# A change to a kernel

A Trainium2 kernel in Tile for eight cores. Each change is traced through the code before it is run; then its result is given, and at the end why.

## The inputs

From the reference program:

~~~python
kernel_name = 'mk_cond_resid_d1_seqx_r2_696c7f'
~~~

The reference program's inputs, by name, type and shape, before any split over the cores:

~~~text
x: bfloat16 [4, 1024, 512]
cond_256: bfloat16 [4, 128]
L0_cond_Wq: bfloat16 [512, 512]
L0_cond_Wk: bfloat16 [512, 512]
L0_cond_Wv: bfloat16 [512, 512]
L0_cond_Wo: bfloat16 [512, 512]
L0_cond_g1w: bfloat16 [512, 128]
L0_cond_g1b: bfloat16 [512]
L0_cond_b1w: bfloat16 [512, 128]
L0_cond_b1b: bfloat16 [512]
L0_cond_g2w: bfloat16 [512, 128]
L0_cond_g2b: bfloat16 [512]
L0_cond_b2w: bfloat16 [512, 128]
L0_cond_b2b: bfloat16 [512]
L0_cond_gate_w: bfloat16 [2048, 512]
L0_cond_hid_w: bfloat16 [2048, 512]
L0_cond_out_w: bfloat16 [512, 2048]
~~~

## The kernel

This version passes the check below.

~~~python
from contextlib import ExitStack
from itertools import chain
import concourse.bass as bass
from concourse import mybir
from concourse.libnrt import (
    PhysicalAddress,
    get_dma_mask_from_physical,
    logical_to_physical_core_id,
)
from concourse.masks import make_identity
from concourse.kernels.custom_comms.operand import DstId, remote_transfer
BF = mybir.dt.bfloat16
F32 = mybir.dt.float32
ALU = mybir.AluOpType
ACTF = mybir.ActivationFunctionType
ET = mybir.EngineType
P = 128
SC = 32.0 ** -0.5
EPS = 1e-6
REC_LO, REC_HI = 1e-18, 1e18
I32 = mybir.dt.int32
SLOTS = (0, 1, 4, 5, 2, 3, 6, 7)
def input_shard_spec():
    eight = ("core_a", "core_b", "hbm")
    return {
        "x": (("core_a", "core_b"), None, None),
        "cond_256": (("core_a", "core_b"), None),
        "L0_cond_Wq": ("hbm", None),
        "L0_cond_Wk": ("hbm", None),
        "L0_cond_Wv": ("hbm", None),
        "L0_cond_gate_w": (eight, None),
        "L0_cond_hid_w": (eight, None),
        "L0_cond_out_w": (None, eight),
    }
def phys(arm, rank):
    base = arm.logical - arm.logical % 8
    return logical_to_physical_core_id(base + rank, arm.node_id_4, trn_type="TRN2")
def route(arm, rank):
    dst = phys(arm, rank)
    return PhysicalAddress.from_phys(dst, node_id=arm.node_id_4), get_dma_mask_from_physical(arm.pa.phys, dst)
def kernel(tc, ins, outs):
    nc = tc.nc
    W = {k[len("L0_cond_"):]: v for k, v in ins.items() if k.startswith("L0_cond_")}
    x, cond = ins["x"], ins["cond_256"]
    orow = outs[0][:, :, :].rearrange("b (h q) d -> (b h) q d", h=2)
    with ExitStack() as stack:
        stack.enter_context(tc.manual_schedule(engines={ET.PE, ET.Activation, ET.DVE, ET.Pool}))
        cp = stack.enter_context(tc.sbuf_pool(name="const", bufs=1))
        wp = stack.enter_context(tc.sbuf_pool(name="work", bufs=2))
        fb = stack.enter_context(tc.sbuf_pool(name="fb", bufs=1))
        early_ctx = tc.sbuf_pool(name="early", bufs=1)
        ep = early_ctx.__enter__()
        pre_ctx = tc.psum_pool(name="pre", bufs=7)
        pp = pre_ctx.__enter__()
        every = cp.tile([P, 8, 3072], BF, name="every")
        PIECES = [(0, 2, 0, 512), (2, 1, 0, 512), (3, 1, 0, 256), (3, 1, 256, 512)]
        gats = {pc: cp.tile([P, 8, pc[1], pc[3] - pc[2]], BF, name=f"gat{i}") for i, pc in enumerate(PIECES)}
        ofull = [cp.tile([P, 2, 2, 256], BF, name=f"ofull{b}") for b in range(2)]
        mine = ep.tile([P, 3072], BF, name="mine")
        xs = ep.tile([P, 8, 512], BF, name="xs")
        gw = cp.tile([P, 4, 4, P], BF, name="gw")
        gb = cp.tile([P, 4, 4], BF, name="gb")
        tcol = cp.tile([P, 1], BF, name="tcol")
        wq = ep.tile([P, 2, 512], BF, name="wq")
        wk = ep.tile([P, 2, 512], BF, name="wk")
        wv = ep.tile([P, 2, 512], BF, name="wv")
        wg = ep.tile([P, 2, 512], BF, name="wg")
        wh = ep.tile([P, 2, 512], BF, name="wh")
        wd = ep.tile([P, 4, 256], BF, name="wd")
        wo = cp.tile([P, 4, 512], BF, name="wo")
        xo = cp.tile([P, 4, 512], BF, name="xo")
        ld = nc.sync.dma_start
        def xload(a):
            ld(out=xs[:, a:a + 2, :], in_=x[0, a * P:(a + 2) * P, :].rearrange("(t p) d -> p t d", p=P))
        def condload(i, n):
            ld(out=gw[:, i], in_=W[n + "w"].rearrange("(p c) t -> p c t", p=P))
            ld(out=gb[:, i], in_=W[n + "b"].rearrange("(p c) -> p c", p=P))
        def wload(t, n):
            ld(out=t[:], in_=W[n].rearrange("(a p) d -> p a d", p=P))
        xload(0)
        xload(4)
        ld(out=tcol[:], in_=cond[0, :].rearrange("(p o) -> p o", o=1))
        condload(0, "g1")
        condload(1, "b1")
        wload(wk, "Wk")
        wload(wq, "Wq")
        xload(2)
        xload(6)
        wload(wv, "Wv")
        wload(wg, "gate_w")
        wload(wh, "hid_w")
        wload(wd, "out_w")
        wload(wo, "Wo")
        condload(2, "g2")
        condload(3, "b2")
        pid = nc.sync.partition_id()
        own0 = nc.sync.snap((pid % 2) * 512)
        ld(out=xo[:], in_=x[0, bass.ds(own0, 512), :].rearrange("(t p) d -> p t d", p=P))
        ident = cp.tile([P, P], BF, name="ident")
        nhalf = cp.tile([P, 8], F32, name="nhalf")
        warm = cp.tile([P, 1], F32, name="warm")
        hot = cp.tile([P, 512], BF, name="hot")
        nc.vector.memset(hot[:], 0.0)
        vv = cp.tile([P, 8, 8, 33], BF, name="vv")
        nc.vector.memset(warm[:], 0.0)
        nc.scalar.activation(warm[:], warm[:], ACTF.Exp)
        nc.gpsimd.memset(nhalf[:], -0.5)
        make_identity(nc, ident[:])
        nc.gpsimd.memset(vv[:, :, :, 32:33], 1.0)
        ms = cp.tile([P, 8], F32, name="ms")
        rs = cp.tile([P, 8], F32, name="rs")
        xr = ep.tile([P, 8, 512], BF, name="xr")
        xnT = ep.tile([P, 4, 1024], BF, name="xnT")
        gbv = cp.tile([P, 4, 4], F32, name="gbv")
        gT = [cp.tile([P, 8, P], BF, name=f"gT{i}") for i in range(2)]
        wqT = ep.tile([P, 4, 256], BF, name="wqT")
        wkT = ep.tile([P, 4, 256], BF, name="wkT")
        wvT = ep.tile([P, 4, 256], BF, name="wvT")
        woT = cp.tile([P, 4, 512], BF, name="woT")
        qT = cp.tile([P, 2, 1024], BF, name="qT")
        kT = cp.tile([P, 2, 1024], BF, name="kT")
        def rms(ssq, rstd, n):
            v = wp.tile([P, 8], F32, name="rmsv")
            nc.vector.tensor_scalar(v[:, :n], ssq, 1.0 / 512, EPS, ALU.mult, ALU.add)
            nc.gpsimd.tensor_tensor(rstd, v[:, :n], nhalf[:, :n], ALU.pow)
        def sumsq(a):
            junk = wp.tile([P, 512], BF, name="junk")
            nc.scalar.activation(junk[:], xs[:, a], ACTF.Square, accum_out=ms[:, a:a + 1])
            junk = wp.tile([P, 512], BF, name="junkv")
            nc.vector.tensor_tensor_reduce(junk[:], xs[:, a + 1], xs[:, a + 1], 1.0, 0.0, ALU.mult, ALU.add, ms[:, a + 1:a + 2])
            rms(ms[:, a:a + 2], rs[:, a:a + 2], 2)
        def rescale(a):
            for t in (a, a + 1):
                nc.vector.tensor_scalar(xr[:, t], xs[:, t], rs[:, t:t + 1], None, ALU.mult)
        def copy(eng, dst, src):
            (nc.vector.tensor_copy if eng == "v" else nc.scalar.copy)(dst, src)
        def wtrans_group(pool, tag, dst, src, na, b0, per, eng, stride=False):
            pt = pool.tile([P, per, na * P], BF, name=tag)
            for b in range(per):
                for a in range(na):
                    s = src[:, a, b0 + b::4] if stride else src[:, a, (b0 + b) * P:(b0 + b + 1) * P]
                    nc.tensor.transpose(pt[:, b, a * P:(a + 1) * P], s, ident[:])
            copy(eng, dst[:, b0:b0 + per, :], pt[:])
        def cond_trans(pool, tag, i0, eng):
            pt = pool.tile([P, 8, P], BF, name=tag)
            for i in range(2):
                for c in range(4):
                    nc.tensor.transpose(pt[:, i * 4 + c], gw[:, i0 + i, c], ident[:])
            copy(eng, gT[i0 // 2][:], pt[:])
        def cond_mm(pool, tag, i0):
            pv = pool.tile([P, 8], F32, name=tag)
            for j in range(8):
                nc.tensor.matmul(pv[:, j:j + 1], gT[i0 // 2][:, j], tcol[:], start=j == 0, stop=True, skip_group_check=True)
            nc.vector.tensor_tensor(gbv[:, i0:i0 + 2].rearrange("p i c -> p (i c)"), pv[:],
                                    gb[:, i0:i0 + 2].rearrange("p i c -> p (i c)"), ALU.add)
        def affine(c, hb, src, eng):
            dst = xnT[:, c, hb * 512:(hb + 1) * 512]
            if eng == "a":
                nc.scalar.activation(dst, src, ACTF.Identity, bias=gbv[:, 1, c:c + 1], scale=gbv[:, 0, c:c + 1])
            else:
                nc.vector.tensor_scalar(dst, src, gbv[:, 0, c:c + 1], gbv[:, 1, c:c + 1], ALU.mult, ALU.add)
        def proj_mm(ps, w, quad, tb_, c):
            nc.tensor.matmul(ps[:], w[:, c, quad * P:(quad + 1) * P], xnT[:, c, tb_ * 512:(tb_ + 1) * 512], start=c == 0, stop=c == 3)
        def proj(dst, w, quad, tb_, key):
            ps = psm.tile([P, 512], F32, name="mm")
            for c in range(4):
                proj_mm(ps, w, quad, tb_, c)
            nc.vector.tensor_copy(dst[:, quad, tb_ * 512:(tb_ + 1) * 512], ps[:])
            done.add((key, quad, tb_))
            yield 1060
        def vproj(s):
            ps = psm.tile([P, 2, 256], F32, name="mm")
            for i in range(2):
                for c in range(4):
                    nc.tensor.matmul(ps[:, i], xnT[:, c, (s + i) * P:(s + i + 1) * P], wvT[:, c, :], start=c == 0, stop=c == 3)
            nc.vector.tensor_copy(vv[:, s:s + 2, :, 0:32], ps[:].rearrange("p s (h d) -> p s h d", h=8))
            done.update({("v", s), ("v", s + 1)})
            yield 1060
        def run(g):
            for _ in g:
                pass
        done = set()
        hpt = pp.tile([P, 512], F32, name="heat", bufs=1)
        def heat(n):
            for _ in range(n):
                nc.tensor.matmul(hpt[:], hot[:, 0:P], hot[:], start=True, stop=True)
        heat(10)
        sumsq(0)
        sumsq(4)
        rescale(0)
        rescale(4)
        pts = [pp.tile([P, 512], BF, name="pre") for c in range(4)]
        def xt(hs):
            for c in range(4):
                for s in (2 * hs, 2 * hs + 1):
                    nc.tensor.transpose(pts[c][:, s * P:(s + 1) * P], xr[:, SLOTS[s], c::4], ident[:])
        cond_trans(pp, "pre", 0, "a")
        xt(0)
        wtrans_group(pp, "pre", wkT, wk, 2, 0, 4, "a", True)
        xt(1)
        cond_mm(pp, "pre", 0)
        wtrans_group(pp, "pre", wqT, wq, 2, 0, 4, "a", True)
        for c in range(4):
            affine(c, 0, pts[c][:], "v")
        def sq_act(a):
            junk = wp.tile([P, 512], BF, name="junk")
            nc.scalar.activation(junk[:], xs[:, a], ACTF.Square, accum_out=ms[:, a:a + 1])
        def sq_dve(a):
            junk = wp.tile([P, 512], BF, name="junkv")
            nc.vector.tensor_tensor_reduce(junk[:], xs[:, a], xs[:, a], 1.0, 0.0, ALU.mult, ALU.add, ms[:, a:a + 1])
        sq_act(2)
        sq_act(6)
        sq_act(7)
        sq_dve(3)
        rms(ms[:, 2:4], rs[:, 2:4], 2)
        heat(2)
        psk = pp.tile([P, 512], F32, name="pre")
        for c in range(4):
            proj_mm(psk, wkT, 0, 0, c)
            if c < 3:
                heat(1)
        copy("v", kT[:, 0, 0:512], psk[:])
        psq = pp.tile([P, 512], F32, name="pre")
        for c in range(4):
            proj_mm(psq, wqT, 0, 0, c)
        copy("a", qT[:, 0, 0:512], psq[:])
        rms(ms[:, 6:8], rs[:, 6:8], 2)
        rescale(2)
        wtrans_group(pp, "pre", wvT, wv, 2, 0, 4, "v", True)
        rescale(6)
        heat(2)
        done.update({("k", 0, 0), ("q", 0, 0)})
        for gt in gats.values():
            nc.gpsimd.memzero(gt[:])
        pre_ctx.__exit__(None, None, None)
        pss = stack.enter_context(tc.psum_pool(name="ps_s", bufs=2, reuse_waits="tile"))
        psa = stack.enter_context(tc.psum_pool(name="ps_acc", bufs=2, reuse_waits="tile"))
        psm = stack.enter_context(tc.psum_pool(name="ps_mm", bufs=2, reuse_waits="tile"))
        cc = stack.enter_context(tc.collective(
            replica_groups=[list(range(8))],
            shared_outs=[every[:], ofull[0][:], ofull[1][:]] + [gt[:] for gt in gats.values()], sems=7))
        state = {}
        def filler_a():
            pt = [psm.tile([P, 2, 512], BF, name="mm") for _ in range(2)]
            for hc in range(2):
                for c in (2 * hc, 2 * hc + 1):
                    for s in range(4):
                        nc.tensor.transpose(pt[hc][:, c % 2, s * P:(s + 1) * P], xr[:, SLOTS[4 + s], c::4], ident[:])
                for c in (2 * hc, 2 * hc + 1):
                    affine(c, 1, pt[hc][:, c % 2], "v")
                yield 560
            yield from vproj(0)
            yield from proj(kT, wkT, 0, 1, "k")
            yield from vproj(2)
            mv = mine[:].rearrange("p (w k h) -> p w k h", w=3, k=4)
            for dst, src in ((mv[:, 0], wg), (mv[:, 1], wh)):
                wtrans_group(psm, "mm", dst, src, 2, 0, 4, "v", True)
                yield 560
            wtrans_group(psm, "mm", mine[:, 2048:3072].rearrange("p (k h) -> p k h", k=2), wd, 4, 0, 2, "v")
            yield 560
            done.add("mine")
            state["inc"] = cc.remote_dma_broadcast_einops(every[:], mine[:], remote_sem=cc.sems[0], repeat="R p f -> S p R f")
            yield from vproj(4)
            yield from proj(kT, wkT, 1, 0, "k")
            yield from proj(qT, wqT, 1, 0, "q")
            yield from vproj(6)
            yield from proj(kT, wkT, 1, 1, "k")
            for quad in range(2):
                yield from proj(qT, wqT, quad, 1, "q")
            done.add("early")
            for b0 in (0, 2):
                wtrans_group(psm, "mm", woT, wo, 4, b0, 2, "v")
                yield 560
            cond_trans(psm, "mm", 2, "v")
            yield 560
            cond_mm(psm, "mm", 2)
            yield 100
        ob = [cp.tile([P, 4, 256], BF, name=f"ob{b}") for b in range(2)]
        recs = [cp.tile([P, 4, 8], F32, name=f"recs{b}") for b in range(2)]
        cnt = cp.tile([P, 2], BF, name="cnt")
        ones = cp.tile([P, 1], BF, name="ones")
        nc.gpsimd.memset(ones[:], 1.0)
        flag = cp.tile([1, 2], I32, name="flag")
        ms2 = cp.tile([P, 4], F32, name="ms2")
        rs2 = cp.tile([P, 4], F32, name="rs2")
        class Fill:
            def __init__(self):
                self.q = []
                self.debt = 0.0
            def one(self):
                try:
                    return next(self.q[0])
                except StopIteration:
                    self.q.pop(0)
                    return 0
            def step(self, ns):
                self.debt += ns
                while self.q and self.debt > 0:
                    self.debt -= abs(self.one())
                if not self.q:
                    self.debt = 0.0
            def until(self, key):
                while key not in done:
                    self.debt -= self.one()
            def drain(self):
                while self.q:
                    self.one()
        fill = Fill()
        units = [(b, (2 * q, 2 * q + 1), m) for b in range(2) for q in range(2) for m in range(8)]
        Sx, accs = {}, {}
        def emit_qk(u):
            b, ps, m = u
            quad = ps[0] // 2
            fill.until(("q", quad, b))
            fill.until(("k", quad, m // 4))
            S = [pss.tile([P, 2, 512], F32, name="S") for _ in ps]
            for n, p in enumerate(ps):
                for i in range(2):
                    h = 2 * p + i
                    r = slice(32 * (h % 4), 32 * (h % 4) + 32)
                    nc.tensor.matmul(S[n][:, i], kT[r, quad, m * P:(m + 1) * P], qT[r, quad, b * 512:(b + 1) * 512], start=True, stop=True)
            for n, p in enumerate(ps):
                pT = wp.tile([P, 2, 512], BF, name="pT", bufs=8)
                nc.scalar.activation(pT[:], S[n][:], ACTF.Exp, scale=SC)
                Sx[b, p, m] = pT
        def emit_pv(u):
            b, ps, m = u
            fill.until(("v", m))
            for p in ps:
                if m == 0:
                    accs[b, p] = psa.tile([P, 8, 33], F32, name="acc")
                acc = accs[b, p]
                pT = Sx.pop((b, p, m))
                for i in range(2):
                    for t in range(4):
                        k = i * 4 + t
                        nc.tensor.matmul(acc[:, k], pT[:, i, t * P:(t + 1) * P], vv[:, m, 2 * p + i], start=(m == 0 and k == 0), stop=m == 7, skip_group_check=True)
                if m == 7:
                    rec = recs[b][:, p]
                    nc.vector.reciprocal(rec, acc[:, :, 32])
                    dst = ob[b][:, :, p * 64:(p + 1) * 64].rearrange("p t (i d) -> p i t d", i=2)
                    nc.vector.tensor_tensor(
                        dst, acc[:, :, 0:32].rearrange("p (i t) d -> p i t d", i=2),
                        rec.rearrange("p (i t) -> p i t", i=2).unsqueeze(3).to_broadcast([P, 2, 4, 32]), ALU.mult)
        qF = qT[:].rearrange("p a l -> p (a l)")
        kF = kT[:].rearrange("p a l -> p (a l)")
        vF = vv[:].rearrange("p m h d -> p (m h d)")
        oF = [o[:].rearrange("p t d -> p (t d)") for o in ob]
        GENG = mybir.ALL_ENGINES
        def guard_count(b):
            t = wp.tile([P, 32], F32, name="gt")
            r = recs[b][:].rearrange("p a k -> p (a k)")
            nc.vector.tensor_scalar(t[:], r, REC_LO, None, ALU.is_ge)
            nc.vector.scalar_tensor_tensor(t[:], r, REC_HI, t[:], ALU.is_le, ALU.mult, accum_out=cnt[:, b:b + 1])
        def guard_flag(b):
            ps = psm.tile([1, 1], F32, name="mm")
            nc.tensor.matmul(ps[:], cnt[:, b:b + 1], ones[:], start=True, stop=True)
            nc.vector.tensor_copy(flag[:, b:b + 1], ps[:])
        def guard(b):
            v = nc.values_load(flag[:, b:b + 1], engines=GENG, min_val=0, max_val=4096)
            with tc.If(v < 4096, preferred_fallthrough_block=False):
                with tc.For_i(0, 2) as quad:
                    with tc.For_i(0, 4) as t:
                        for j in range(4):
                            r = slice(32 * j, 32 * j + 32)
                            kz = fb.tile([P, 1024], BF, name="kz")
                            nc.vector.memset(kz[:], 0.0)
                            nc.vector.tensor_copy(kz[r, :], kF[r, bass.ds(quad * 1024, 1024)])
                            mx = fb.tile([P, 8], F32, name="fmx")
                            pT = fb.tile([P, 2, 512], BF, name="fp")
                            S = [psm.tile([P, 512], F32, name="mm") for _ in range(2)]
                            for i in range(2):
                                nc.tensor.matmul(S[i][:], qF[:, bass.ds(quad * 1024 + t * P + b * 512, P)],
                                                 kz[:, i * 512:(i + 1) * 512], start=True, stop=True)
                                nc.vector.reduce_max(mx[:, i:i + 1], S[i][:], axis=mybir.AxisListType.X)
                            nc.vector.tensor_tensor(mx[:, 2:3], mx[:, 0:1], mx[:, 1:2], ALU.max)
                            nc.vector.tensor_scalar(mx[:, 3:4], mx[:, 2:3], -SC, None, ALU.mult)
                            for i in range(2):
                                nc.scalar.activation(pT[:, i], S[i][:], ACTF.Exp, bias=mx[:, 3:4], scale=SC, accum_out=mx[:, 4 + i:5 + i])
                            nc.vector.tensor_tensor(mx[:, 6:7], mx[:, 4:5], mx[:, 5:6], ALU.add)
                            nc.vector.reciprocal(mx[:, 7:8], mx[:, 6:7])
                            pt = psm.tile([P, 8, P], BF, name="mm")
                            for m in range(8):
                                nc.tensor.transpose(pt[:, m], pT[:, m // 4, (m % 4) * P:(m % 4 + 1) * P], ident[:])
                            pn = fb.tile([P, 2, 512], BF, name="fn")
                            nc.vector.tensor_copy(pn[:].rearrange("p i q -> p (i q)"), pt[:].rearrange("p m q -> p (m q)"))
                            po = psm.tile([P, 32], F32, name="mm")
                            for m in range(8):
                                nc.tensor.matmul(po[:], pn[:, m // 4, (m % 4) * P:(m % 4 + 1) * P],
                                                 vF[:, bass.ds(quad * 132 + m * 264 + j * 33, 32)], start=m == 0, stop=m == 7)
                            nc.vector.tensor_scalar(oF[b][:, bass.ds(t * 256 + quad * P + j * 32, 32)], po[:], mx[:, 7:8], None, ALU.mult)
        def exchange(b):
            for arm in tc.SwitchCoreId([ET.Pool], n=256):
                s = arm.logical % 2
                tr = []
                for d in range(2):
                    pa, mask = route(arm, arm.logical % 8 - s + d)
                    tr.append(remote_transfer(
                        dst_ids=[DstId(rid=pa.rid, pnc=pa.pnc)], dma_engine_mask=mask & (0xFF00 if d else 0xFF),
                        remote_sem=cc.sems[1 + b].sem, src=ob[b][:, 2 * d:2 * d + 2, :], dst=ofull[b][:, s]))
                cc.remote_dma_fused(tr)
        late = {}
        def mlp(b, ghpool, ghname, wide):
            lp = late["lp"]
            x1, xx = late["x1"], late["xx"]
            yield -3500
            cc.wait_inc(cc.sems[1 + b], 16, acquire=[ofull[b][:]])
            oT = lp.tile([P, 4, 256], BF, name="oT")
            pt = psm.tile([P, 4, 256], BF, name="mm")
            for c in range(4):
                for t in range(2):
                    nc.tensor.transpose(pt[:, c, t * P:(t + 1) * P], ofull[b][:, c // 2, t, (c % 2) * P:(c % 2 + 1) * P], ident[:])
            nc.vector.tensor_copy(oT[:], pt[:])
            yield 560
            yield -900
            xr2 = lp.tile([P, 2, 512], BF, name="xr2")
            for t in range(2):
                ps = psm.tile([P, 512], F32, name="mm")
                for c in range(4):
                    nc.tensor.matmul(ps[:], oT[:, c, t * P:(t + 1) * P], woT[:, c, :], start=c == 0, stop=c == 3)
                g = 2 * b + t
                nc.vector.tensor_tensor(x1[:, g], ps[:], xo[:, g], ALU.add)
                junk = lp.tile([P, 512], BF, name="junk2")
                if wide:
                    nc.scalar.activation(junk[:], x1[:, g], ACTF.Square, accum_out=ms2[:, g:g + 1])
                else:
                    nc.vector.tensor_tensor_reduce(junk[:], x1[:, g], x1[:, g], 1.0, 0.0, ALU.mult, ALU.add, ms2[:, g:g + 1])
                yield 1060
            rms(ms2[:, 2 * b:2 * b + 2], rs2[:, 2 * b:2 * b + 2], 2)
            for t in range(2):
                g = 2 * b + t
                nc.gpsimd.tensor_tensor(xx[:, g], x1[:, g], xo[:, g], ALU.add)
            for t in range(2):
                g = 2 * b + t
                nc.vector.tensor_scalar(xr2[:, t], x1[:, g], rs2[:, g:g + 1], None, ALU.mult)
            yield -3500
            x2T = lp.tile([P, 4, 256], BF, name="x2T")
            pt = psm.tile([P, 4, 256], BF, name="mm")
            for c in range(4):
                for t in range(2):
                    nc.tensor.transpose(pt[:, c, t * P:(t + 1) * P], xr2[:, t, c::4], ident[:])
            for c in range(4):
                nc.vector.tensor_scalar(x2T[:, c], pt[:, c], gbv[:, 2, c:c + 1], gbv[:, 3, c:c + 1], ALU.mult, ALU.add)
            yield 560
            yield -900
            h = lp.tile([P, 16, 256], BF, name="h")
            if b == 0:
                cc.wait_inc(cc.sems[0], state["inc"], acquire=[every[:]])
            h0 = 0
            while h0 < 16:
                n = 2 if "attn" in done and h0 % 2 == 0 else 1
                gh = (pss if "attn" in done else psm).tile([P, 2, n, 256], F32, name="S" if "attn" in done else "mm")
                for wi in range(2):
                    for q in range(n):
                        r, o = (h0 + q) // 2, ((h0 + q) % 2) * P
                        for k in range(4):
                            f = wi * 1024 + k * 256 + o
                            nc.tensor.matmul(gh[:, wi, q], every[:, r, f:f + P], x2T[:, k], start=k == 0, stop=k == 3)
                th = lp.tile([P, n, 256], BF, name="th", bufs=3)
                nc.scalar.activation(th[:], gh[:, 0], ACTF.Tanh, scale=0.5)
                t1 = lp.tile([P, n, 256], F32, name="t1", bufs=3)
                nc.vector.scalar_tensor_tensor(t1[:], th[:], 1.0, gh[:, 0], ALU.add, ALU.mult)
                nc.vector.scalar_tensor_tensor(h[:, h0:h0 + n], t1[:], 0.5, gh[:, 1], ALU.mult, ALU.mult)
                h0 += n
                yield 1070 * n
            done.add(("h", b))
            res = lp.tile([P, 2, 512], BF, name="res")
            pieces = [(0, 0, 512), (1, 0, 256), (1, 256, 512)] if wide else [(0, 0, 512), (1, 0, 512)]
            for t, c0, c1 in pieces:
                ps = psm.tile([P, 512], F32, name="mm")
                for hc in range(16):
                    r, o = hc // 2, 2048 + (hc % 2) * 512
                    nc.tensor.matmul(ps[:, c0:c1], h[:, hc, t * P:(t + 1) * P], every[:, r, o + c0:o + c1], start=hc == 0, stop=hc == 15)
                    yield 0.52 * (c1 - c0)
                nc.vector.tensor_tensor(res[:, t, c0:c1], ps[:, c0:c1], xx[:, 2 * b + t, c0:c1], ALU.add)
                if wide:
                    sem = cc.sems[4 + t + (c0 > 0)]
                    send(2 * b + t, 1, c0, c1, res[:, t:t + 1, c0:c1], sem)
                    recv(2 * b + t, 1, c0, c1, sem)
            if not wide:
                send(0, 2, 0, 512, res[:], cc.sems[3])
        stores = []
        def store(dst, src):
            st = nc.sync.dma_start(out=dst, in_=src)
            for other in stores:
                tc.declare_no_dep(st.ins, other.ins, reason="output stores are disjoint")
            stores.append(st)
        def send(g, n, c0, c1, src, sem):
            for arm in tc.SwitchCoreId([ET.Pool], n=256):
                rank = arm.logical % 8
                if rank:
                    pa, mask = route(arm, 0)
                    cc.remote_dma(gats[g, n, c0, c1][:, rank], src, remote_sem=sem, pid=pa.pnc, routing_id=pa.rid, dma_engine_mask=mask)
            store(orow[0, g * P:(g + n) * P, c0:c1].rearrange("(t p) d -> p t d", p=P), src)
        def recv(g, n, c0, c1, sem):
            for arm in tc.SwitchCoreId([ET.Pool], n=256):
                if arm.logical % 8 == 0:
                    tot = sum(bin(get_dma_mask_from_physical(phys(arm, r), arm.pa.phys)).count("1") for r in range(1, 8))
                    cc.wait_inc(sem, tot, acquire=[gats[g, n, c0, c1][:]])
            for t in range(n):
                store(orow[1:8, (g + t) * P:(g + t + 1) * P, c0:c1].rearrange("r p d -> p r d"), gats[g, n, c0, c1][:, 1:8, t])
        def late_recv():
            recv(0, 2, 0, 512, cc.sems[3])
            yield 0
        LAG = 4
        fill.q.append(filler_a())
        nq = npv = 0
        issued = consumed = clock = 0
        for i in range(len(units) + LAG):
            if i < len(units):
                clock += len(units[i][1])
            else:
                clock += 1
            while nq < len(units) and issued + len(units[nq][1]) <= clock + 1:
                u = units[nq]
                if u == (1, (0, 1), 0):
                    fill.until("early")
                    early_ctx.__exit__(None, None, None)
                    late["lp"] = lp = stack.enter_context(tc.sbuf_pool(name="late", bufs=2, reuse_waits="tile"))
                    late["x1"] = lp.tile([P, 4, 512], F32, name="x1", bufs=1)
                    late["xx"] = lp.tile([P, 4, 512], F32, name="xx", bufs=1)
                emit_qk(u)
                nq += 1
                issued += len(u[1])
            while npv < len(units) and consumed + len(units[npv][1]) <= clock - LAG:
                u = units[npv]
                emit_pv(u)
                npv += 1
                consumed += len(u[1])
                if u == (0, (2, 3), 7):
                    guard_count(0)
                elif u == (1, (0, 1), 0):
                    guard_flag(0)
                elif u == (1, (0, 1), 1):
                    guard(0)
                    exchange(0)
                    fill.q.append(chain(mlp(0, psm, "mm", False), late_recv()))
            if i < 31:
                fill.step(1100 if i == 0 else 1350 if i < 8 else 700 if i < 17 else 1000 if i < 21 else 1600)
        while npv < len(units):
            emit_pv(units[npv])
            npv += 1
        done.add("attn")
        guard_count(1)
        fill.step(2140)
        guard_flag(1)
        fill.step(1600)
        guard(1)
        exchange(1)
        last = mlp(1, pss, "S", True)
        pauses = 0
        for ns in last:
            if ns < 0:
                fill.step(-ns)
                pauses += 1
            if pauses == 4:
                fill.drain()
        fill.drain()
~~~

## The check

Each version is built for the chip and then run in the instruction-level simulator with its race detector on. The run must end, and the outputs must be finite and agree with the reference within bounds. A version can fail by a data race, a semaphore race, a deadlock, NaN or inf, wrong values, a read of memory that it has not written, or a refusal by the build. The simulator fills memory that was never written with NaN and refuses most reads of bytes that still belong to an earlier tile. Tile gives a tile its slot at its first write; tiles of one tag take their slots in the order in which the code first writes them, while other ready work may be reordered; a deadlock over slots is found when the kernel is built.

## Change 1, to the kernel above

~~~diff
--- before.py
+++ after.py
@@ -1,5 +1,4 @@
 from contextlib import ExitStack
-from itertools import chain
 import concourse.bass as bass
 from concourse import mybir
 from concourse.libnrt import (
@@ -161,25 +160,9 @@
                 nc.vector.tensor_scalar(dst, src, gbv[:, 0, c:c + 1], gbv[:, 1, c:c + 1], ALU.mult, ALU.add)
         def proj_mm(ps, w, quad, tb_, c):
             nc.tensor.matmul(ps[:], w[:, c, quad * P:(quad + 1) * P], xnT[:, c, tb_ * 512:(tb_ + 1) * 512], start=c == 0, stop=c == 3)
-        def proj(dst, w, quad, tb_, key):
-            ps = psm.tile([P, 512], F32, name="mm")
-            for c in range(4):
-                proj_mm(ps, w, quad, tb_, c)
-            nc.vector.tensor_copy(dst[:, quad, tb_ * 512:(tb_ + 1) * 512], ps[:])
-            done.add((key, quad, tb_))
-            yield 1060
-        def vproj(s):
-            ps = psm.tile([P, 2, 256], F32, name="mm")
-            for i in range(2):
-                for c in range(4):
-                    nc.tensor.matmul(ps[:, i], xnT[:, c, (s + i) * P:(s + i + 1) * P], wvT[:, c, :], start=c == 0, stop=c == 3)
-            nc.vector.tensor_copy(vv[:, s:s + 2, :, 0:32], ps[:].rearrange("p s (h d) -> p s h d", h=8))
-            done.update({("v", s), ("v", s + 1)})
-            yield 1060
         def run(g):
             for _ in g:
                 pass
-        done = set()
         hpt = pp.tile([P, 512], F32, name="heat", bufs=1)
         def heat(n):
             for _ in range(n):
@@ -229,7 +212,6 @@
         wtrans_group(pp, "pre", wvT, wv, 2, 0, 4, "v", True)
         rescale(6)
         heat(2)
-        done.update({("k", 0, 0), ("q", 0, 0)})
         for gt in gats.values():
             nc.gpsimd.memzero(gt[:])
         pre_ctx.__exit__(None, None, None)
@@ -240,41 +222,6 @@
             replica_groups=[list(range(8))],
             shared_outs=[every[:], ofull[0][:], ofull[1][:]] + [gt[:] for gt in gats.values()], sems=7))
         state = {}
-        def filler_a():
-            pt = [psm.tile([P, 2, 512], BF, name="mm") for _ in range(2)]
-            for hc in range(2):
-                for c in (2 * hc, 2 * hc + 1):
-                    for s in range(4):
-                        nc.tensor.transpose(pt[hc][:, c % 2, s * P:(s + 1) * P], xr[:, SLOTS[4 + s], c::4], ident[:])
-                for c in (2 * hc, 2 * hc + 1):
-                    affine(c, 1, pt[hc][:, c % 2], "v")
-                yield 560
-            yield from vproj(0)
-            yield from proj(kT, wkT, 0, 1, "k")
-            yield from vproj(2)
-            mv = mine[:].rearrange("p (w k h) -> p w k h", w=3, k=4)
-            for dst, src in ((mv[:, 0], wg), (mv[:, 1], wh)):
-                wtrans_group(psm, "mm", dst, src, 2, 0, 4, "v", True)
-                yield 560
-            wtrans_group(psm, "mm", mine[:, 2048:3072].rearrange("p (k h) -> p k h", k=2), wd, 4, 0, 2, "v")
-            yield 560
-            done.add("mine")
-            state["inc"] = cc.remote_dma_broadcast_einops(every[:], mine[:], remote_sem=cc.sems[0], repeat="R p f -> S p R f")
-            yield from vproj(4)
-            yield from proj(kT, wkT, 1, 0, "k")
-            yield from proj(qT, wqT, 1, 0, "q")
-            yield from vproj(6)
-            yield from proj(kT, wkT, 1, 1, "k")
-            for quad in range(2):
-                yield from proj(qT, wqT, quad, 1, "q")
-            done.add("early")
-            for b0 in (0, 2):
-                wtrans_group(psm, "mm", woT, wo, 4, b0, 2, "v")
-                yield 560
-            cond_trans(psm, "mm", 2, "v")
-            yield 560
-            cond_mm(psm, "mm", 2)
-            yield 100
         ob = [cp.tile([P, 4, 256], BF, name=f"ob{b}") for b in range(2)]
         recs = [cp.tile([P, 4, 8], F32, name=f"recs{b}") for b in range(2)]
         cnt = cp.tile([P, 2], BF, name="cnt")
@@ -283,49 +230,115 @@
         flag = cp.tile([1, 2], I32, name="flag")
         ms2 = cp.tile([P, 4], F32, name="ms2")
         rs2 = cp.tile([P, 4], F32, name="rs2")
-        class Fill:
+        SEM = 0.2
+        now = {"pe": 0.0, "act": 0.0, "dve": 0.0, "pool": 0.0}
+        at = {}
+        banks = [0.0, 0.0]
+        nbank = [0]
+        def op(eng, dur, ready=0.0):
+            now[eng] = max(now[eng], ready) + dur
+            return now[eng] + SEM
+        def bank():
+            return banks[nbank[0] % 2]
+        def take(release):
+            banks[nbank[0] % 2] = release
+            nbank[0] += 1
+        def proj(dst, w, quad, tb_, key):
+            yield max(bank(), at["x", tb_]), 1.07
+            ps = psm.tile([P, 512], F32, name="mm")
+            for c in range(4):
+                proj_mm(ps, w, quad, tb_, c)
+            nc.vector.tensor_copy(dst[:, quad, tb_ * 512:(tb_ + 1) * 512], ps[:])
+            at[key, quad, tb_] = op("dve", 0.6, op("pe", 1.07, max(bank(), at["x", tb_])))
+            take(at[key, quad, tb_])
+        def vproj(s):
+            yield max(bank(), at["x", s // 4]), 1.07
+            ps = psm.tile([P, 2, 256], F32, name="mm")
+            for i in range(2):
+                for c in range(4):
+                    nc.tensor.matmul(ps[:, i], xnT[:, c, (s + i) * P:(s + i + 1) * P], wvT[:, c, :], start=c == 0, stop=c == 3)
+            nc.vector.tensor_copy(vv[:, s:s + 2, :, 0:32], ps[:].rearrange("p s (h d) -> p s h d", h=8))
+            at["v", s] = at["v", s + 1] = op("dve", 0.6, op("pe", 1.07, max(bank(), at["x", s // 4])))
+            take(at["v", s])
+        def wtrans(dst, src, na, b0, per, stride):
+            yield bank(), 0.56
+            wtrans_group(psm, "mm", dst, src, na, b0, per, "v", stride)
+            take(op("dve", 0.6, op("pe", 0.56, bank())))
+        def filler_a():
+            for hc in range(2):
+                yield max(bank(), at["xr"]), 0.56
+                pt = psm.tile([P, 2, 512], BF, name="mm")
+                for c in (2 * hc, 2 * hc + 1):
+                    for s in range(4):
+                        nc.tensor.transpose(pt[:, c % 2, s * P:(s + 1) * P], xr[:, SLOTS[4 + s], c::4], ident[:])
+                e = op("pe", 0.56, max(bank(), at["xr"]))
+                for c in (2 * hc, 2 * hc + 1):
+                    affine(c, 1, pt[:, c % 2], "v")
+                    at["x", 1] = op("dve", 0.45, e)
+                take(at["x", 1])
+            yield from vproj(0)
+            yield from proj(kT, wkT, 0, 1, "k")
+            yield from vproj(2)
+            mv = mine[:].rearrange("p (w k h) -> p w k h", w=3, k=4)
+            yield from wtrans(mv[:, 0], wg, 2, 0, 4, True)
+            yield from wtrans(mv[:, 1], wh, 2, 0, 4, True)
+            yield from wtrans(mine[:, 2048:3072].rearrange("p (k h) -> p k h", k=2), wd, 4, 0, 2, False)
+            state["inc"] = cc.remote_dma_broadcast_einops(every[:], mine[:], remote_sem=cc.sems[0], repeat="R p f -> S p R f")
+            at["every"] = now["dve"] + 22.0
+            yield from vproj(4)
+            yield from proj(kT, wkT, 1, 0, "k")
+            yield from proj(qT, wqT, 1, 0, "q")
+            yield from vproj(6)
+            yield from proj(kT, wkT, 1, 1, "k")
+            for quad in range(2):
+                yield from proj(qT, wqT, quad, 1, "q")
+            at["early"] = 0.0
+            for b0 in (0, 2):
+                yield from wtrans(woT, wo, 4, b0, 2, False)
+            yield bank(), 0.56
+            cond_trans(psm, "mm", 2, "v")
+            e = op("dve", 0.6, op("pe", 0.56, bank()))
+            take(e)
+            yield max(bank(), e), 0.1
+            cond_mm(psm, "mm", 2)
+            take(op("dve", 0.1, op("pe", 0.1, max(bank(), e))))
+        class Source:
             def __init__(self):
                 self.q = []
-                self.debt = 0.0
-            def one(self):
-                try:
-                    return next(self.q[0])
-                except StopIteration:
+                self.head = None
+            def add(self, g):
+                self.q.append(g)
+            def peek(self):
+                while self.head is None and self.q:
+                    self.head = next(self.q[0], None)
+                    if self.head is None:
+                        self.q.pop(0)
+                return self.head
+            def emit(self):
+                self.peek()
+                self.head = next(self.q[0], None)
+                if self.head is None:
                     self.q.pop(0)
-                    return 0
-            def step(self, ns):
-                self.debt += ns
-                while self.q and self.debt > 0:
-                    self.debt -= abs(self.one())
-                if not self.q:
-                    self.debt = 0.0
-            def until(self, key):
-                while key not in done:
-                    self.debt -= self.one()
-            def drain(self):
-                while self.q:
-                    self.one()
-        fill = Fill()
+        fill, chain_b, urgent = Source(), Source(), Source()
         units = [(b, (2 * q, 2 * q + 1), m) for b in range(2) for q in range(2) for m in range(8)]
         Sx, accs = {}, {}
         def emit_qk(u):
             b, ps, m = u
             quad = ps[0] // 2
-            fill.until(("q", quad, b))
-            fill.until(("k", quad, m // 4))
             S = [pss.tile([P, 2, 512], F32, name="S") for _ in ps]
             for n, p in enumerate(ps):
                 for i in range(2):
                     h = 2 * p + i
                     r = slice(32 * (h % 4), 32 * (h % 4) + 32)
                     nc.tensor.matmul(S[n][:, i], kT[r, quad, m * P:(m + 1) * P], qT[r, quad, b * 512:(b + 1) * 512], start=True, stop=True)
+            e = op("pe", 0.49, max(at["q", quad, b], at["k", quad, m // 4], at.get("S", 0.0)))
             for n, p in enumerate(ps):
                 pT = wp.tile([P, 2, 512], BF, name="pT", bufs=8)
                 nc.scalar.activation(pT[:], S[n][:], ACTF.Exp, scale=SC)
                 Sx[b, p, m] = pT
+                at["S"] = at["exp", u] = op("act", 0.904, e)
         def emit_pv(u):
             b, ps, m = u
-            fill.until(("v", m))
             for p in ps:
                 if m == 0:
                     accs[b, p] = psa.tile([P, 8, 33], F32, name="acc")
@@ -335,6 +348,7 @@
                     for t in range(4):
                         k = i * 4 + t
                         nc.tensor.matmul(acc[:, k], pT[:, i, t * P:(t + 1) * P], vv[:, m, 2 * p + i], start=(m == 0 and k == 0), stop=m == 7, skip_group_check=True)
+                e = op("pe", 0.23, max(at["exp", u], at["v", m], at.get("acc", 0.0) if m == 0 else 0.0))
                 if m == 7:
                     rec = recs[b][:, p]
                     nc.vector.reciprocal(rec, acc[:, :, 32])
@@ -342,6 +356,9 @@
                     nc.vector.tensor_tensor(
                         dst, acc[:, :, 0:32].rearrange("p (i t) d -> p i t d", i=2),
                         rec.rearrange("p (i t) -> p i t", i=2).unsqueeze(3).to_broadcast([P, 2, 4, 32]), ALU.mult)
+                    at["accn"] = op("dve", 0.6, e)
+            if m == 7:
+                at["acc"] = at["accn"]
         qF = qT[:].rearrange("p a l -> p (a l)")
         kF = kT[:].rearrange("p a l -> p (a l)")
         vF = vv[:].rearrange("p m h d -> p (m h d)")
@@ -400,84 +417,119 @@
                         remote_sem=cc.sems[1 + b].sem, src=ob[b][:, 2 * d:2 * d + 2, :], dst=ofull[b][:, s]))
                 cc.remote_dma_fused(tr)
         late = {}
-        def mlp(b, ghpool, ghname, wide):
+        def guarded(b):
+            guard_count(b)
+            e = op("dve", 0.2)
+            yield max(bank(), e), 0.1
+            guard_flag(b)
+            e = op("dve", 0.1, op("pe", 0.1, max(bank(), e)))
+            take(e)
+            yield e, 1.5
+            guard(b)
+            for eng in ("pe", "act", "dve"):
+                op(eng, 1.2, e)
+            exchange(b)
+            at["o", b] = now["pe"] + 3.0
+            (chain_b if b else fill).add(mlp(b))
+        def mlp(b):
             lp = late["lp"]
             x1, xx = late["x1"], late["xx"]
-            yield -3500
             cc.wait_inc(cc.sems[1 + b], 16, acquire=[ofull[b][:]])
+            yield max(bank(), at["o", b]), 0.56
             oT = lp.tile([P, 4, 256], BF, name="oT")
             pt = psm.tile([P, 4, 256], BF, name="mm")
             for c in range(4):
                 for t in range(2):
                     nc.tensor.transpose(pt[:, c, t * P:(t + 1) * P], ofull[b][:, c // 2, t, (c % 2) * P:(c % 2 + 1) * P], ident[:])
             nc.vector.tensor_copy(oT[:], pt[:])
-            yield 560
-            yield -900
+            e = op("dve", 0.6, op("pe", 0.56, max(bank(), at["o", b])))
+            take(e)
             xr2 = lp.tile([P, 2, 512], BF, name="xr2")
             for t in range(2):
+                yield max(bank(), e), 1.07
                 ps = psm.tile([P, 512], F32, name="mm")
                 for c in range(4):
                     nc.tensor.matmul(ps[:], oT[:, c, t * P:(t + 1) * P], woT[:, c, :], start=c == 0, stop=c == 3)
                 g = 2 * b + t
                 nc.vector.tensor_tensor(x1[:, g], ps[:], xo[:, g], ALU.add)
+                d = op("dve", 0.6, op("pe", 1.07, max(bank(), e)))
+                take(d)
                 junk = lp.tile([P, 512], BF, name="junk2")
-                if wide:
+                if b:
                     nc.scalar.activation(junk[:], x1[:, g], ACTF.Square, accum_out=ms2[:, g:g + 1])
+                    d = op("act", 0.62, d)
                 else:
                     nc.vector.tensor_tensor_reduce(junk[:], x1[:, g], x1[:, g], 1.0, 0.0, ALU.mult, ALU.add, ms2[:, g:g + 1])
-                yield 1060
+                    d = op("dve", 0.6, d)
             rms(ms2[:, 2 * b:2 * b + 2], rs2[:, 2 * b:2 * b + 2], 2)
+            d = op("pool", 0.67, op("dve", 0.1, d))
+            for t in range(2):
+                g = 2 * b + t
+                nc.vector.tensor_scalar(xr2[:, t], x1[:, g], rs2[:, g:g + 1], None, ALU.mult)
+                e = op("dve", 0.4, d)
             for t in range(2):
                 g = 2 * b + t
                 nc.gpsimd.tensor_tensor(xx[:, g], x1[:, g], xo[:, g], ALU.add)
-            for t in range(2):
-                g = 2 * b + t
-                nc.vector.tensor_scalar(xr2[:, t], x1[:, g], rs2[:, g:g + 1], None, ALU.mult)
-            yield -3500
+            yield max(bank(), e), 0.56
             x2T = lp.tile([P, 4, 256], BF, name="x2T")
             pt = psm.tile([P, 4, 256], BF, name="mm")
             for c in range(4):
                 for t in range(2):
                     nc.tensor.transpose(pt[:, c, t * P:(t + 1) * P], xr2[:, t, c::4], ident[:])
+            e = op("pe", 0.56, max(bank(), e))
             for c in range(4):
                 nc.vector.tensor_scalar(x2T[:, c], pt[:, c], gbv[:, 2, c:c + 1], gbv[:, 3, c:c + 1], ALU.mult, ALU.add)
-            yield 560
-            yield -900
+                d = op("dve", 0.32, e)
+            take(d)
+            at["x2", b] = d
             h = lp.tile([P, 16, 256], BF, name="h")
             if b == 0:
                 cc.wait_inc(cc.sems[0], state["inc"], acquire=[every[:]])
             h0 = 0
             while h0 < 16:
-                n = 2 if "attn" in done and h0 % 2 == 0 else 1
-                gh = (pss if "attn" in done else psm).tile([P, 2, n, 256], F32, name="S" if "attn" in done else "mm")
+                wide = "attn" in at and h0 % 2 == 0
+                n = 2 if wide else 1
+                ready = max(d, at["every"], (0.0 if "attn" in at else bank()))
+                yield ready, 1.07 * n
+                wide = "attn" in at
+                n = 2 if wide and h0 % 2 == 0 else 1
+                gh = (pss if wide else psm).tile([P, 2, n, 256], F32, name="S" if wide else "mm")
                 for wi in range(2):
                     for q in range(n):
                         r, o = (h0 + q) // 2, ((h0 + q) % 2) * P
                         for k in range(4):
                             f = wi * 1024 + k * 256 + o
                             nc.tensor.matmul(gh[:, wi, q], every[:, r, f:f + P], x2T[:, k], start=k == 0, stop=k == 3)
+                e = op("pe", 1.07 * n, ready)
                 th = lp.tile([P, n, 256], BF, name="th", bufs=3)
                 nc.scalar.activation(th[:], gh[:, 0], ACTF.Tanh, scale=0.5)
                 t1 = lp.tile([P, n, 256], F32, name="t1", bufs=3)
                 nc.vector.scalar_tensor_tensor(t1[:], th[:], 1.0, gh[:, 0], ALU.add, ALU.mult)
                 nc.vector.scalar_tensor_tensor(h[:, h0:h0 + n], t1[:], 0.5, gh[:, 1], ALU.mult, ALU.mult)
+                e = op("dve", 0.47 * n + 0.2, op("act", 0.27 * n, e))
+                if not wide:
+                    take(e)
                 h0 += n
-                yield 1070 * n
-            done.add(("h", b))
+            hr = e
             res = lp.tile([P, 2, 512], BF, name="res")
-            pieces = [(0, 0, 512), (1, 0, 256), (1, 256, 512)] if wide else [(0, 0, 512), (1, 0, 512)]
+            pieces = [(0, 0, 512), (1, 0, 256), (1, 256, 512)] if b else [(0, 0, 512), (1, 0, 512)]
             for t, c0, c1 in pieces:
-                ps = psm.tile([P, 512], F32, name="mm")
-                for hc in range(16):
-                    r, o = hc // 2, 2048 + (hc % 2) * 512
-                    nc.tensor.matmul(ps[:, c0:c1], h[:, hc, t * P:(t + 1) * P], every[:, r, o + c0:o + c1], start=hc == 0, stop=hc == 15)
-                    yield 0.52 * (c1 - c0)
+                ps = None
+                for hq in range(0, 16, 4):
+                    yield max(hr, bank()), 0.0021 * (c1 - c0)
+                    if ps is None:
+                        ps = psm.tile([P, 512], F32, name="mm")
+                    for hc in range(hq, hq + 4):
+                        r, o = hc // 2, 2048 + (hc % 2) * 512
+                        nc.tensor.matmul(ps[:, c0:c1], h[:, hc, t * P:(t + 1) * P], every[:, r, o + c0:o + c1], start=hc == 0, stop=hc == 15)
+                    e = op("pe", 0.0021 * (c1 - c0), max(hr, bank()))
                 nc.vector.tensor_tensor(res[:, t, c0:c1], ps[:, c0:c1], xx[:, 2 * b + t, c0:c1], ALU.add)
-                if wide:
+                take(op("dve", 0.6, e))
+                if b:
                     sem = cc.sems[4 + t + (c0 > 0)]
                     send(2 * b + t, 1, c0, c1, res[:, t:t + 1, c0:c1], sem)
                     recv(2 * b + t, 1, c0, c1, sem)
-            if not wide:
+            if not b:
                 send(0, 2, 0, 512, res[:], cc.sems[3])
         stores = []
         def store(dst, src):
@@ -499,60 +551,68 @@
                     cc.wait_inc(sem, tot, acquire=[gats[g, n, c0, c1][:]])
             for t in range(n):
                 store(orow[1:8, (g + t) * P:(g + t + 1) * P, c0:c1].rearrange("r p d -> p r d"), gats[g, n, c0, c1][:, 1:8, t])
-        def late_recv():
-            recv(0, 2, 0, 512, cc.sems[3])
-            yield 0
-        LAG = 4
-        fill.q.append(filler_a())
+        for quad, hb in ((0, 0),):
+            at["k", quad, hb] = at["q", quad, hb] = 0.0
+        at["x", 0] = 0.0
+        at["xr"] = 0.7
+        fill.add(filler_a())
         nq = npv = 0
-        issued = consumed = clock = 0
-        for i in range(len(units) + LAG):
-            if i < len(units):
-                clock += len(units[i][1])
-            else:
-                clock += 1
-            while nq < len(units) and issued + len(units[nq][1]) <= clock + 1:
+        EPSL, SLACK = 0.05, 0.35
+        while npv < len(units):
+            cand = []
+            if urgent.peek():
+                cand.append((urgent.peek()[0], 0, urgent.emit))
+            starved = False
+            if nq < len(units):
+                b, ps, m = units[nq]
+                kq, kk = ("q", ps[0] // 2, b), ("k", ps[0] // 2, m // 4)
+                if kq not in at or kk not in at:
+                    starved = True
+                elif nq - npv < 4:
+                    cand.append((max(at[kq], at[kk], at.get("S", 0.0)), 1, "qk"))
+            if npv < nq:
+                u = units[npv]
+                if ("v", u[2]) not in at:
+                    starved = True
+                else:
+                    cand.append((max(at["exp", u], at["v", u[2]], at.get("acc", 0.0) if u[2] == 0 else 0.0), 2, "pv"))
+            qk_ready = [c[0] for c in cand if c[1] == 1]
+            if fill.peek():
+                r, dur = fill.peek()
+                free = starved or not qk_ready or ("mlp0" in at) or max(now["pe"], r) + dur <= qk_ready[0] + SLACK
+                if free:
+                    cand.append((r, 0.5 if starved else 3, fill.emit))
+            ready = [c for c in cand if c[0] <= now["pe"] + EPSL]
+            pick = min(ready, key=lambda c: c[1]) if ready else min(cand, key=lambda c: c[0])
+            if pick[2] == "qk":
                 u = units[nq]
                 if u == (1, (0, 1), 0):
-                    fill.until("early")
+                    while "early" not in at:
+                        fill.emit()
                     early_ctx.__exit__(None, None, None)
                     late["lp"] = lp = stack.enter_context(tc.sbuf_pool(name="late", bufs=2, reuse_waits="tile"))
                     late["x1"] = lp.tile([P, 4, 512], F32, name="x1", bufs=1)
                     late["xx"] = lp.tile([P, 4, 512], F32, name="xx", bufs=1)
                 emit_qk(u)
                 nq += 1
-                issued += len(u[1])
-            while npv < len(units) and consumed + len(units[npv][1]) <= clock - LAG:
+            elif pick[2] == "pv":
                 u = units[npv]
                 emit_pv(u)
                 npv += 1
-                consumed += len(u[1])
-                if u == (0, (2, 3), 7):
-                    guard_count(0)
-                elif u == (1, (0, 1), 0):
-                    guard_flag(0)
-                elif u == (1, (0, 1), 1):
-                    guard(0)
-                    exchange(0)
-                    fill.q.append(chain(mlp(0, psm, "mm", False), late_recv()))
-            if i < 31:
-                fill.step(1100 if i == 0 else 1350 if i < 8 else 700 if i < 17 else 1000 if i < 21 else 1600)
-        while npv < len(units):
-            emit_pv(units[npv])
-            npv += 1
-        done.add("attn")
-        guard_count(1)
-        fill.step(2140)
-        guard_flag(1)
-        fill.step(1600)
-        guard(1)
-        exchange(1)
-        last = mlp(1, pss, "S", True)
-        pauses = 0
-        for ns in last:
-            if ns < 0:
-                fill.step(-ns)
-                pauses += 1
-            if pauses == 4:
-                fill.drain()
-        fill.drain()
+                if u[1:] == ((2, 3), 7):
+                    urgent.add(guarded(u[0]))
+                    if u[0] == 0:
+                        at["mlp0"] = 0.0
+            else:
+                pick[2]()
+        at["attn"] = 0.0
+        late_recv = False
+        while urgent.peek() or chain_b.peek() or fill.peek():
+            order = [urgent, chain_b, fill] if ("x2", 1) not in at else [fill, chain_b]
+            cand = [(x.peek()[0], i, x) for i, x in enumerate(order) if x.peek()]
+            ready = [c for c in cand if c[0] <= now["pe"] + EPSL]
+            pick = min(ready, key=lambda c: c[1]) if ready else min(cand, key=lambda c: c[0])
+            pick[2].emit()
+            if not late_recv and not fill.peek() and ("x2", 1) in at:
+                recv(0, 2, 0, 512, cc.sems[3])
+                late_recv = True
~~~

### Trace

1. Hunks in order.
 - The `chain` import goes; old `proj`, `vproj`, `done` and `filler_a` go.
 - A model of engine time arrives: `now`, `at`, `banks`, `op`, `take`. It emits nothing.
 - New `proj`, `vproj`, `wtrans` and `filler_a` yield `(ready, dur)` and allocate "mm" tiles from `psm` (bufs=2) after the yield.
 - `Fill` becomes `Source`, with queues `fill`, `chain_b` and `urgent`.
 - `emit_qk` and `emit_pv` lose `fill.until` and record times; tags "S", "pT", "acc" stay.
 - `guarded(b)` wraps `guard_count`, `guard_flag`, `guard`, `exchange` and adds `mlp(b)`.
 - `mlp` yields before each stage; its output pieces yield every four `hc`.
 - The driver becomes a greedy picker, then a tail loop with `late_recv`.

2. Do q, k, v exist before their readers? A qk candidate needs `kq` and `kk` in `at`; a pv candidate needs `("v", u[2])`. Each key is set in the same resumption that emits the copy. `at["x", 0]`, k(0,0) and q(0,0) are seeded, and the prologue writes those halves. `starved` gives the filler priority 0.5, ahead of qk. Closed.

3. pT slots: bufs=8, two tiles per unit. `nq - npv < 4` allows four units in flight, eight tiles; a ninth write follows a pv that frees two. "acc": two tiles per quad, and pv is in unit order, so m=7 of one quad precedes m=0 of the next. Closed.

4. Can `mlp(0)` start before `late["lp"]` exists? `guarded(0)` is queued after pv 15. qk 16 and pv 15 become ready at the same `at["S"]`/`at["exp", u]` value, and qk has the lower rank number and stands first in `cand`. If q(0,1) is missing, `starved` puts filler ahead of pv. So qk 16 opens the pool first, after `while "early" not in at`. Closed.

5. Semaphores: `exchange(b)` is emitted before `mlp(b)` is added, so `cc.wait_inc(cc.sems[1 + b], 16, ...)` follows the sends in each core's program. `state["inc"]` is set long before `sems[0]` is waited on. Pieces of b=1 use sems 4, 5, 6; b=0 uses 3. `recv(0, ...)` needs `("x2", 1)` and an empty `fill`, and is reached before the tail ends. Closed.

6. "mm" slots held across yields. Filler stages open and finish a tile in one resumption. `mlp` pieces do not: `ps = psm.tile(...)` is written at hq=0 and read only by `tensor_tensor(res...)` after hq=12, with three yields between. `guard` needs both slots: `S = [psm.tile([P, 512], F32, name="mm") for _ in range(2)]`, both written and then both read by Exp after the combined max. Question: can `guard(1)` be emitted while a piece of `mlp(0)` is open? If so, S[1] needs the slot of `ps`, whose remaining matmuls stand after the guard in the manually scheduled PE order. That is a cycle.

7. For `guard(0)` the filler holds no tile across a yield, and `mlp(0)` is added only after it. Closed. For `guard(1)` the modelled clock must be followed.

8. Take qk 16 as time 0, microseconds, with the leftover filler absorbed in the early gaps.
 - qk 16 ends at 0.49, its second exp at 2.50, so S is ready at 2.70. pv 15 ends at 0.95; DVE finishes the reciprocals at 2.12.
 - `guard_count` gives 2.52; flag is emitted then; qk 17 runs 2.70 to 3.19; `guard(0)` takes PE to 4.39, so `at["o", 0]` = 7.39.
 - oT runs 7.39 to 7.95. The x1 stages run 9.36 to 11.50. The rms chain makes x2T ready near 15.8, and `d` is 18.04.
 - qk 22 starts at 16.9. Gate 0 runs 18.04 to 19.11, gate 1 to 20.18, since qk 23 (19.6) is not ready at 19.11.

9. Steady trip: qk 23 at 20.18, pv 22 ends at 21.13, gates 2 and 3 end at 22.20 and 23.27, qk 24 at 23.27. The period is about 3.09 with two gates per unit; the banks are ready in time (gate 4 waits for 24.02, before 24.22). Gates 14 and 15 therefore follow qk 29, ending near 41.8. "attn" is not yet set, so all sixteen gates use `psm`.

10. Last trips.
 - qk 30 starts at 41.81; `hr` is about 43.35; S about 44.51.
 - Piece 0 quarter 1 runs 43.35 to 44.43, and quarter 2 to 45.50, as qk 31 is just over EPSL away.
 - qk 31 and pv 30 end at 46.45. Quarters 3 and 4 end at 48.59 and close piece 0.
 - pv 31 ends at 49.05 and the main loop ends.

11. Tail, order `[urgent, chain_b, fill]`. `urgent.peek()` emits `guard_count(1)`; its ready time is about 50.62, after two DVE normalisations.
 - Meanwhile `fill` opens piece 1: quarter 1 to 50.12, quarter 2 to 51.19.
 - `guard_flag(1)` is emitted and takes the other "mm" slot briefly; its result is ready at 51.79.
 - At 51.29 only `fill` is ready: quarter 3 to 52.36.
 - Now `urgent` is ready with rank 0, and `guard(1)` is emitted with piece 1 at hc=11 of 15.
 So `ps` holds one slot and only one is left for S[0] and S[1].

12. How firm is the phase? Small errors move the clock by a quarter or so. A tile is open after quarters 1, 2 and 3 of four, and closed only on the boundary. Should the gates be later by several stages, the guard would fall in the wide gates, which use `pss`, and nothing would be open. The old driver had budgeted about 20 us of filler for some 29 us of stages ahead of the pieces, so there the guard met no open piece.

13. Could the slot be freed otherwise? The release of `ps` needs hq=12 and its DVE add, both emitted after the `tc.If` body. PE is in `manual_schedule`, so those matmuls are not moved forward; the Trainium skill's TensorE page also keeps MATMULs in program order. The If branch being untaken at run time does not help, since slots are assigned when the kernel is built. Not closed.

14. Remaining places. `mlp(0)` and `mlp(1)` may each hold one open piece, two slots in all, and neither needs a second one to finish. Wide gates in the tail use "S" tiles within one resumption; an odd h0 takes n=1. Moving the `xx` add after `xr2` keeps it ahead of its reader. These close.

15. Weighing: data, semaphores and ordering hold. The one surviving fault is the two-slot "mm" tag: `guard(1)` needs two slots while an `mlp(0)` output tile stays open across yields. By the hand-run clock it is open. The forecast is a slot deadlock found at build; the remaining doubt is the modelled phase.

Verdict before the run: it deadlocks (chance of passing: 27 in 100).

### Result

The version deadlocked.

~~~text
concourse.bass_interp.DeadlockException: Deadlock detected!
Tile mm_2191 (needed by I-2161, BassTileConditionalBlock from kernel.py::378) is waiting for a slot of tag 'mm' (without tag= or offset=, a tile's tag is its name) of pool 'ps_mm' (bufs=2); only 1 of that tag's slots is held (by mm_2131), but this control-flow block can't start until as many are free as its body uses.
If the tiles on a line above must be live at the same time, raise bufs= for their tag or give some of them another tag.
Core 0, ins I-2338, BassTileSwitchBlock from kernel.py::410 deadlocked waiting for instruction I-2337, InstTensorScalarPtr from kernel.py::408 to complete in instruction I-2338
Core 0, ins I-2338, BassTileSwitchBlock from kernel.py::410 deadlocked waiting for instruction I-2261, InstTensorScalarPtr from kernel.py::408 to complete in instruction I-2338
Core 0, ins I-2338, BassTileSwitchBlock from kernel.py::410 deadlocked waiting for instruction I-2161, BassTileConditionalBlock from kernel.py::378 to start in instruction I-2338
Core 0, ins I-2595, InstRemoteWaitInc from kernel.py::437 deadlocked waiting for instruction I-2357, InstRemoteDMAHostgenTriggerAnt from kernel.py::418 to start in instruction I-2595
Core 0, ins I-2595, InstRemoteWaitInc from kernel.py::437 deadlocked waiting for instruction I-2508, InstRemoteDMAHostgenTriggerAnt from kernel.py::418 to start in instruction I-2595
~~~

## Trying a fix

Steps 6 and 11 found this fault. `mm_2131` is most likely the open `ps` of `mlp(0)`. I-2161 (line 378) is the `tc.If` of `guard(1)`, whose body, with `mm_2191`, needs both slots of 'mm' (bufs=2). The repair tried here closes the piece before the guard.

~~~diff
--- before.py
+++ after.py
@@ -426,4 +426,6 @@
             take(e)
             yield e, 1.5
+            while state.get("open"):
+                fill.emit()
             guard(b)
             for eng in ("pe", "act", "dve"):
@@ -519,4 +521,5 @@
                     yield max(hr, bank()), 0.0021 * (c1 - c0)
                     if ps is None:
+                        state["open"] = True
                         ps = psm.tile([P, 512], F32, name="mm")
                     for hc in range(hq, hq + 4):
@@ -526,4 +529,5 @@
                 nc.vector.tensor_tensor(res[:, t, c0:c1], ps[:, c0:c1], xx[:, 2 * b + t, c0:c1], ALU.add)
                 take(op("dve", 0.6, e))
+                state["open"] = False
                 if b:
                     sem = cc.sems[4 + t + (c0 > 0)]
~~~

Before `guard(1)`, `fill.emit()` now issues the remaining quarters and the DVE add of the open piece, so both 'mm' slots can come free. The next piece yields before it allocates. `guard_flag` needs one slot beside an open piece, and two open pieces in the tail fill two slots yet close without a third. The bank count is unchanged. The remaining risk is a second fault that this deadlock hid, in the tail's interleaving or the late `recv`. Chance of passing: 84 in 100.

The patched version passed the check.

The run confirms that the build passes once an open piece is closed before `guard(1)`; it does not show which piece was open, and the patched version was not run on a chip. The patch cures the fault and keeps the quarter yields. It gives up emitting `guard(1)` between two quarters. The picker could instead hold back `urgent` while a piece is open. No run tested a hunk alone.

## Why change 1 failed

A control-flow block whose body itself first writes its tiles of a tag starts only when as many of that tag's slots are free as its body uses, as the message states for 'mm'. A tile whose remaining matmuls stand after the block in the manually scheduled PE order cannot free its slot for it. Before the change, `mlp` also yielded inside a piece, but the driver's filler budget kept open pieces of `mlp(0)` away from `guard(1)`; the greedy picker removed that protection.

On a chip. The build stops while the instructions are being ordered, so no program exists and nothing reaches a chip.

The trace in hindsight. The forecast was right. Steps 6 and 11 decided it: a piece open across yields meets a guard that needs two slots.

Step 6 is right that the guard needs both slots, but the wait comes earlier than at S[1]: by the message the whole block cannot start. Step 11's "only one is left for S[0] and S[1]" is right as a count.

The clock in steps 8 to 11 is a hand model. The failing run and the pass of the patched version bear out that the guard met an open piece, but not the exact quarter. Step 11's 50.62 leaves out the DVE add that closes piece 0: the model gives about 50.99, and the flag still follows quarter 2 at 51.19. Step 12's doubt about phase is settled for this build.

Step 14's case of two open pieces, one per `mlp`, is not shown by the runs: the output does not say whether it arose.

To carry over. When a generator is split at new yields, or its driver may resume it in a new order, list every tile open at each yield and check that any control-flow block that can be emitted there still finds as many free slots of that tag as its body uses.
